# Ordering of the broadcast modulation tensor before the GpSimd weight preparation in the attention block

A Trainium2 kernel in raw Bass, reviewed for correctness before it was run.

## The reference

~~~python
import numpy as np
import jax
import jax.numpy as jnp
def _softmax(x, axis=-1):
    return jax.nn.softmax(x, axis=axis)
def _gelu(x):
    return jax.nn.gelu(x, approximate=True)
def _silu(x):
    return jax.nn.silu(x)
def _sigmoid(x):
    return jax.nn.sigmoid(x)
def _layernorm(x, axis=-1, eps=1e-05):
    m = jnp.mean(x, axis=axis, keepdims=True)
    v = jnp.var(x, axis=axis, keepdims=True)
    return (x - m) / jnp.sqrt(v + eps)
def _scatter_add(tgt, idx, src, axis=0):
    return tgt.at[idx].add(src)
def _segment_sum(src, seg, n):
    return jax.ops.segment_sum(src, seg, n)
kernel_name = 'mk_adaln_d1_jaxref_r4_3fa73c'
def setup_inputs(seed: int=0):
    np.random.seed(seed)
    _w = jnp.asarray
    def _L0_attn_setup():
        import jax, jax.numpy as jnp
        import numpy as np
        import math
        D_MODEL, N_HEADS, D_K, D_C, D_HR = (256, 8, 128, 32, 32)
        B, S = (4, 512)
        key = jax.random.key(seed)
        ks = jax.random.split(key, 17)
        def lin(k, fan_in, fan_out):
            lim = 1.0 / math.sqrt(fan_in)
            kw, kb = jax.random.split(k)
            W = jax.random.uniform(kw, (fan_in, fan_out), jnp.float32, -lim, lim)
            b = jax.random.uniform(kb, (fan_out,), jnp.float32, -lim, lim)
            return (W, b)
        W_DQ, b_DQ = lin(ks[0], D_MODEL, D_C)
        W_UQ, b_UQ = lin(ks[1], D_C, N_HEADS * D_K)
        W_DKV, b_DKV = lin(ks[2], D_MODEL, D_C)
        W_UK, b_UK = lin(ks[3], D_C, N_HEADS * D_K)
        W_UV, b_UV = lin(ks[4], D_C, N_HEADS * D_K)
        W_QR, b_QR = lin(ks[5], D_C, N_HEADS * D_HR)
        W_KR, b_KR = lin(ks[6], D_MODEL, D_HR)
        W_O, b_O = lin(ks[7], N_HEADS * D_K, D_MODEL)
        h_t = jax.random.normal(ks[8], (B, S, D_MODEL), jnp.float32)
        return {'h_t': h_t, 'W_DQ': W_DQ, 'b_DQ': b_DQ, 'W_UQ': W_UQ, 'b_UQ': b_UQ, 'W_DKV': W_DKV, 'b_DKV': b_DKV, 'W_UK': W_UK, 'b_UK': b_UK, 'W_UV': W_UV, 'b_UV': b_UV, 'W_QR': W_QR, 'b_QR': b_QR, 'W_KR': W_KR, 'b_KR': b_KR, 'W_O': W_O, 'b_O': b_O}
    _L0_attn_in = _L0_attn_setup()
    def _L0_ffn_setup():
        import math
        import jax, jax.numpy as jnp
        import numpy as np
        NUM_EXPERTS = 8
        CAPACITY_FACTOR = 1.5
        key = jax.random.key(seed)
        ks = jax.random.split(key, 4)
        B, T, D, F, E = (4, 512, 256, 1024, NUM_EXPERTS)
        scale = 0.02
        return {'x': jax.random.normal(ks[0], (B, T, D), dtype=jnp.float32), 'router_w': jax.random.normal(ks[1], (E, D), dtype=jnp.float32) * scale, 'w1': jax.random.normal(ks[2], (E, D, F), dtype=jnp.float32) * scale, 'b1': jnp.zeros((E, F), dtype=jnp.float32), 'w2': jax.random.normal(ks[3], (E, F, D), dtype=jnp.float32) * scale, 'b2': jnp.zeros((E, D), dtype=jnp.float32)}
    _L0_ffn_in = _L0_ffn_setup()
    _L0_c = _w((lambda *s: np.random.randn(*s).astype(np.float32) * 0.05)(4, 256))
    _L0_wmod = _w((lambda *s: np.random.randn(*s).astype(np.float32) * 0.05)(256, 6 * 256) * 256 ** (-0.5))
    _d = {'L0_attn_h_t': _L0_attn_in['h_t'], 'L0_attn_W_DQ': _L0_attn_in['W_DQ'], 'L0_attn_b_DQ': _L0_attn_in['b_DQ'], 'L0_attn_W_UQ': _L0_attn_in['W_UQ'], 'L0_attn_b_UQ': _L0_attn_in['b_UQ'], 'L0_attn_W_DKV': _L0_attn_in['W_DKV'], 'L0_attn_b_DKV': _L0_attn_in['b_DKV'], 'L0_attn_W_UK': _L0_attn_in['W_UK'], 'L0_attn_b_UK': _L0_attn_in['b_UK'], 'L0_attn_W_UV': _L0_attn_in['W_UV'], 'L0_attn_b_UV': _L0_attn_in['b_UV'], 'L0_attn_W_QR': _L0_attn_in['W_QR'], 'L0_attn_b_QR': _L0_attn_in['b_QR'], 'L0_attn_W_KR': _L0_attn_in['W_KR'], 'L0_attn_b_KR': _L0_attn_in['b_KR'], 'L0_attn_W_O': _L0_attn_in['W_O'], 'L0_attn_b_O': _L0_attn_in['b_O'], 'L0_ffn_router_w': _L0_ffn_in['router_w'], 'L0_ffn_w1': _L0_ffn_in['w1'], 'L0_ffn_b1': _L0_ffn_in['b1'], 'L0_ffn_w2': _L0_ffn_in['w2'], 'L0_ffn_b2': _L0_ffn_in['b2'], 'L0_c': _L0_c, 'L0_wmod': _L0_wmod}
    _x0 = _d['L0_attn_h_t']
    _d['L0_attn_h_t'] = jax.random.normal(jax.random.fold_in(jax.random.key(seed), 1), (4, 1024, 256), dtype=_x0.dtype)
    del _x0
    return _d
def reference(L0_attn_h_t, L0_attn_W_DQ, L0_attn_b_DQ, L0_attn_W_UQ, L0_attn_b_UQ, L0_attn_W_DKV, L0_attn_b_DKV, L0_attn_W_UK, L0_attn_b_UK, L0_attn_W_UV, L0_attn_b_UV, L0_attn_W_QR, L0_attn_b_QR, L0_attn_W_KR, L0_attn_b_KR, L0_attn_W_O, L0_attn_b_O, L0_ffn_router_w, L0_ffn_w1, L0_ffn_b1, L0_ffn_w2, L0_ffn_b2, L0_c, L0_wmod):
    def _L0_attn_ref(h_t, W_DQ, b_DQ, W_UQ, b_UQ, W_DKV, b_DKV, W_UK, b_UK, W_UV, b_UV, W_QR, b_QR, W_KR, b_KR, W_O, b_O):
        import jax, jax.numpy as jnp
        import numpy as np
        import math
        D_MODEL, N_HEADS, D_K, D_C, D_HR = (256, 8, 128, 32, 32)
        B, S = (4, 512)
        b, s, _ = h_t.shape
        c_q = h_t @ W_DQ + b_DQ
        c_kv = h_t @ W_DKV + b_DKV
        q_c = (c_q @ W_UQ + b_UQ).reshape(b, s, N_HEADS, D_K).transpose(0, 2, 1, 3)
        k_c = (c_kv @ W_UK + b_UK).reshape(b, s, N_HEADS, D_K).transpose(0, 2, 1, 3)
        v_c = (c_kv @ W_UV + b_UV).reshape(b, s, N_HEADS, D_K).transpose(0, 2, 1, 3)
        q_r = (c_q @ W_QR + b_QR).reshape(b, s, N_HEADS, D_HR).transpose(0, 2, 1, 3)
        k_r = (h_t @ W_KR + b_KR)[:, None, :, :]
        k_r = jnp.broadcast_to(k_r, (b, N_HEADS, s, D_HR))
        q = jnp.concatenate([q_c, q_r], axis=-1)
        k = jnp.concatenate([k_c, k_r], axis=-1)
        scale = 1.0 / math.sqrt(D_K + D_HR)
        scores = jnp.einsum('bhsd,bhtd->bhst', q, k) * scale
        attn = jax.nn.softmax(scores, axis=-1)
        o = jnp.einsum('bhst,bhtd->bhsd', attn, v_c)
        o = o.transpose(0, 2, 1, 3).reshape(b, s, N_HEADS * D_K)
        return o @ W_O + b_O
    def _L0_ffn_ref(x, router_w, w1, b1, w2, b2):
        import math
        import jax, jax.numpy as jnp
        import numpy as np
        NUM_EXPERTS = 8
        CAPACITY_FACTOR = 1.5
        B, T, D = x.shape
        E = router_w.shape[0]
        N = B * T
        C = max(math.ceil(CAPACITY_FACTOR * N / E), 1)
        x_flat = x.reshape(N, D)
        logits = x_flat @ router_w.T
        probs = jax.nn.softmax(logits, axis=-1)
        chosen_e = jnp.argmax(probs, axis=-1)
        chosen_p = jnp.max(probs, axis=-1)
        onehot = jax.nn.one_hot(chosen_e, E, dtype=jnp.float32)
        pos = jnp.take_along_axis(jnp.cumsum(onehot, axis=0), chosen_e[:, None], axis=1)[:, 0] - 1.0
        pos = pos.astype(jnp.int32)
        kept = pos < C
        pos_c = jnp.clip(pos, 0, C - 1)
        buf = jnp.zeros((E, C, D), dtype=x.dtype).at[chosen_e, pos_c].add(x_flat * kept[:, None].astype(x.dtype))
        h = jax.nn.gelu(jnp.einsum('ecd,edf->ecf', buf, w1) + b1[:, None, :], approximate=False)
        eo = jnp.einsum('ecf,efd->ecd', h, w2) + b2[:, None, :]
        y = eo[chosen_e, pos_c] * (chosen_p * kept.astype(x.dtype))[:, None]
        return y.reshape(B, T, D)
    x = L0_attn_h_t
    mod = (_silu(L0_c) @ L0_wmod).reshape(L0_c.shape[0], 6, 1, -1)
    sa, ca, ga, sb, cb, gb = (mod[:, 0], mod[:, 1], mod[:, 2], mod[:, 3], mod[:, 4], mod[:, 5])
    ga = (2 * (ga >= 0) - 1) * jnp.maximum(jnp.abs(ga), 0.25)
    gb = (2 * (gb >= 0) - 1) * jnp.maximum(jnp.abs(gb), 0.25)
    h = _layernorm(x, axis=-1) * (1 + ca) + sa
    x = x + ga * _L0_attn_ref(h, L0_attn_W_DQ, L0_attn_b_DQ, L0_attn_W_UQ, L0_attn_b_UQ, L0_attn_W_DKV, L0_attn_b_DKV, L0_attn_W_UK, L0_attn_b_UK, L0_attn_W_UV, L0_attn_b_UV, L0_attn_W_QR, L0_attn_b_QR, L0_attn_W_KR, L0_attn_b_KR, L0_attn_W_O, L0_attn_b_O)
    h = _layernorm(x, axis=-1) * (1 + cb) + sb
    x = x + gb * _L0_ffn_ref(h, L0_ffn_router_w, L0_ffn_w1, L0_ffn_b1, L0_ffn_w2, L0_ffn_b2)
    return x
_drawn_inputs = setup_inputs
def setup_inputs(seed=0):
    import zlib
    import numpy as np
    out = dict(_drawn_inputs(seed))
    spreads = {'L0_ffn_b1': (0.0, 0.8), 'L0_ffn_b2': (0.0, 2.0)}
    factors = {'L0_attn_W_DQ': 8.0,
     'L0_attn_b_DQ': 8.0,
     'L0_attn_W_UQ': 8.0,
     'L0_attn_b_UQ': 8.0,
     'L0_attn_W_DKV': 8.0,
     'L0_attn_b_DKV': 8.0,
     'L0_attn_W_UK': 8.0,
     'L0_attn_b_UK': 64.0,
     'L0_attn_W_UV': 8.0,
     'L0_attn_b_UV': 12.696,
     'L0_attn_W_QR': 8.0,
     'L0_attn_b_QR': 8.0,
     'L0_attn_W_KR': 8.0,
     'L0_attn_b_KR': 64.0,
     'L0_attn_W_O': 3.673,
     'L0_attn_b_O': 64.0,
     'L0_ffn_router_w': 7.843,
     'L0_ffn_w1': 8.0,
     'L0_ffn_w2': 8.0,
     'L0_c': 3.267,
     'L0_wmod': 3.277}
    for name, (base, spread) in spreads.items():
        noise = np.random.default_rng([zlib.crc32(name.encode()), seed]).standard_normal(out[name].shape)
        drawn = base * np.exp(spread * noise) if base else spread * noise
        out[name] = jnp.asarray(drawn.astype(out[name].dtype))
    for name, factor in factors.items():
        out[name] = (out[name] * factor).astype(out[name].dtype)
    return out
~~~

## The kernel before

This version failed with a data race:

~~~text
RaceCondition: Single-core race (core 0)
READ(mod) without proper synchronization with prior op WRITE(mod) that updates mod_in to 16, but this READ only waited on mod_in >= 0. The prior op is SDMA packets on HWDGE queue of SP (qSPDynamicHW) engines 0,1,2,3,4,5,6,7,8,9,10,11,12,13,14,15 (#26 on engine 0).
Prior Instruction I-80 :  SP DMACopy wait:S[gates_kept]>=16 out=[dt.float32@mod_set:[[4096, 128], [1, 4096]]] in=[dt.float32@kept_gates_set:[[0, 128], [1, 4096]]] queue=qSPDynamicHW mode=Copy oob_is_err=True cce_op=AluOpType.bypass single_packet=False ant_dge_precooked=True  update:S[mod_in]+=16
Current Instruction I-8951 :  PL TensorTensor out=[dt.float32@projb_set:[[2048, 128], [1, 512]]] in=[dt.float32@proj_set:[[512, 128], [1, 512]], dt.float32@mod_set:[[4096, 128], [0, 2], [1, 256]]] op=AluOpType.mult  update:S[scaled]++1
~~~

Parts that the change does not touch are left out, as marked.

~~~python
from contextlib import ExitStack
import numpy as np
import concourse.bass as bass
from concourse import mybir
fp32 = mybir.dt.float32
fp16 = mybir.dt.float16
bf16 = mybir.dt.bfloat16
i32 = mybir.dt.int32
u32 = mybir.dt.uint32
ALU = mybir.AluOpType
ACT = mybir.ActivationFunctionType
AX = mybir.AxisListType
P = 128
B, S, D = 4, 1024, 256
H, DK, DC, DR = 8, 128, 32, 32
E, F = 8, 1024
N = B * S
CAP = -(-3 * N // (2 * E))
KD = D // P
ST = S // P
NT = N // P
SLOTS = E * CAP
ET = CAP // P
FT = F // P
HALF = 512
LR = DC + DR
QROWS = 3 * DC + 2
SCALE = float(DK + DR) ** -0.5
EPS = 1e-5
VC = 2 * DC + 1
VP = 2 * DC + 2
BLOCKS = E * ET
KRING = 4
def adaln_block(nc, h_t, W_DQ, b_DQ, W_UQ, b_UQ, W_DKV, b_DKV, W_UK, b_UK, W_UV, b_UV, W_QR, b_QR,
# ... lines 35 to 37 left out
    token_rows = nc.dram_tensor("token_rows", [N, D], fp32).ap()
    token_tiles = token_rows.rearrange("(t p) d -> p t d", p=P)
    tbuf = nc.dram_tensor("tbuf", [N, 2 * D], fp32).ap()
    tbuf_tiles = tbuf.rearrange("(t p) d -> p t d", p=P)
    out_rows = out.rearrange("b s d -> (b s) d")
    kept_gates = nc.dram_tensor("kept_gates", [B, 4 * D], fp32).ap()
    ctx = ExitStack()
    with ctx:
        def sem(name):
            return ctx.enter_context(nc.semaphore(name))
        def sb(scope, name, shape, dt=fp32):
            return scope.enter_context(nc.sbuf_tensor(name, shape, dt))
        def ps(scope, name, shape, dt=fp32):
            return scope.enter_context(nc.psum_tensor(name, shape, dt))
# ... lines 52 to 56 left out
        GA, SB_, CB, GB = range(4)
# ... lines 58 to 78 left out
        KA = sb(inner, "KA", [P, N], fp16)
        CQ = sb(inner, "CQ", [QROWS + 1, 2, N], fp16)
        KX = sb(inner, "KX", [QROWS + 1, KRING, S], fp16)
        VV = sb(inner, "VV", [P, NT, VP], fp16)
        V32 = sb(inner, "V32", [P, NT, DC + 1])
        GH = sb(inner, "GH", [P, H, QROWS], fp16)
        GL = sb(inner, "GL", [P, H, QROWS], fp16)
# ... lines 86 to 88 left out
        projb = latents.enter_context(nc.sbuf_tensor("projb", [P, B, KD, D], fp32, side="right"))
        one = ExitStack()
        GROUP = 4
        NG = NT // GROUP
# ... lines 93 to 113 left out
        G = sb(one, "G", [P, H, QROWS])
# ... lines 115 to 142 left out
        gates_kept = sem("gates_kept")
        mod_in = sem("mod_in")
        ln_v = sem("ln_v")
        ln_var = sem("ln_var")
# ... lines 147 to 159 left out
        SHIFT, COLUMNS, GATES, UQ, UKV, PROJ, BIAS, FOLD, SIDE = 0, 1, 2, 4, 6, 7, 9, 10, 12
        GATE_STEPS = 5
# ... lines 162 to 170 left out
        with nc.Block() as block:
            @block.sync
            def _(sp):
# ... lines 174 to 200 left out
                sp.dma_start(mod[:].rearrange("p b m d -> p (b m d)"),
                             kept_gates.rearrange("(a b) n -> a (b n)", a=1).broadcast_to([P, B * 4 * D])).then_inc(mod_in, 16)
            @block.scalar
            def _(ac):
# ... lines 205 to 502 left out
                        for h in range(H):
                            mm(bank[:, 0:D], bvrep[:, h, :], wo[:, h, :], start=h == 0, stop=False)
                        last = mm(bank[:, 0:D], onesrow[:], bo[:], start=False, stop=True)
                    last.then_inc(side_ready, 1)
                te.wait_ge(const_p, 11)
                te.wait_ge(rows_in, 16 * 4)
                nc.tensor.transpose(t_ps[0][:, 0:96], rows[:], ident[0:96, 0:96]).then_inc(turned_rows, 1)
                te.wait_ge(silu_done, 1)
                te.wait_ge(mod_w_in, 16)
                side(SHIFT)
                turn(0)
                side(COLUMNS)
                side(GATES)
                turn(1)
                side(GATES + 1)
                side(UQ)
                latent(0, 0)
                side(UQ + 1)
                turn(2)
                side(UKV)
                latent(0, 1)
                turn(3)
                values(0)
                latent(1, 0)
                turn(4)
                side(PROJ)
                latent(1, 1)
                side(PROJ + 1)
                turn(5)
                values(1)
                side(BIAS)
                latent(2, 0)
                turn(6)
                latent(2, 1)
                side(FOLD)
                turn(7)
                side(FOLD + 1)
                values(2)
                latent(3, 0)
                latent(3, 1)
                values(3)
        one.close()
        two = inner
        o_n = latents.enter_context(nc.sbuf_tensor("o_n", [P, NT, D], fp32, side="right"))
        prob = sb(two, "prob", [P, ST, S])
        prob_top = prob[:].bitcast(bf16).rearrange("p k (s w) -> p k s w", w=2)[:, :, :, 1]
        prob_lo = sb(two, "prob_lo", [P, ST, S], fp16)
        part_max = sb(two, "part_max", [P, 2, ST, 2])
        raw = sb(two, "raw", [P, ST, VC - DC])
        rsum = sb(two, "rsum", [P, ST])
        both = sb(two, "both", [P, ST, DC])
        st_ps = [ps(two, f"st_ps{n}", [P, HALF]) for n in range(2)]
        x_ps = [ps(two, f"x_ps{n}", [P, HALF]) for n in range(3)]
        side_ps = ps(two, "side_ps", [P, HALF])
        acc_ps = ps(two, "acc_ps", [P, ST, P])
        scores_ready = sem("scores_ready")
        exp_done = sem("exp_done")
        sub_pool = sem("sub_pool")
        pv_done = sem("pv_done")
        smax_ready = sem("smax_ready")
        smax_done = sem("smax_done")
        max_done = sem("max_done")
        k_ready = sem("k_ready")
        kh_done = sem("kh_done")
        kl_done = sem("kl_done")
        copied = sem("copied")
        mrow_in = [sem(f"mrow_in{n}") for n in range(2)]
        raw_done = sem("raw_done")
        inverse = sem("inverse")
        summed = sem("summed")
        norm_done = sem("norm_done")
        HEADS = B * H
        HALVES = (0, 1)
        AHEAD = 4
        KEY_SLOTS = (1, 3)
        queries_of = CQ[0:QROWS, :, :].rearrange("c r (g t) -> c r g t", t=ST)
        def whole(n):
            return (3,) if n % 2 else (1, 6)
        def by_pool(n):
            return [k for k in range(ST) if k not in whole(n)]
        pool_before = [sum(len(by_pool(m)) for m in range(n)) for n in range(HEADS)]
        def slots():
            for p in range(-3, HEADS):
                for k in range(ST):
                    yield p, k
        def scores_of(p, k):
            return (p, k + AHEAD) if k + AHEAD < ST else (p + 1, k + AHEAD - ST)
        def is_head(n):
            return 0 <= n < HEADS
        with nc.Block() as block:
            @block.sync
            def _(sp):
                sp.dma_start(CQ[0:QROWS, 1, :], CQ[0:QROWS, 0, :]).then_inc(copied, 16)
                for n in range(HEADS):
                    b = n // H
                    sp.wait_ge(max_done, n + 1)
                    if n >= 2:
                        sp.wait_ge(scores_ready, 2 * ST * (n - 1))
                    sp.dma_start(CQ[QROWS:QROWS + 1, n % 2, b * S:(b + 1) * S].rearrange("a (g t) -> a g t", t=ST),
                                 mz[:, n % 2, :]).then_inc(mrow_in[n % 2], 16)
            @block.tensor
            def _(te):
                mm = nc.tensor.matmul
                def scores(n, k, f):
                    b = n // H
                    i = (n * ST + k) * 2 + f
                    if i >= 2:
                        te.wait_ge(exp_done, i - 1)
                    if k == 0 and f == 0:
                        te.wait_ge(mrow_in[n % 2], 16 * (n // 2 + 1))
                    mm(st_ps[i % 2][:], KX[:, n % KRING, k * P:(k + 1) * P],
                       CQ[:, n % 2, b * S + f * HALF:b * S + (f + 1) * HALF], start=True, stop=True).then_inc(scores_ready, 1)
                def maxima(n, j, f):
                    b = n // H
                    i = (n * ST + j) * 2 + f
                    if i >= 3:
                        te.wait_ge(smax_done, i - 2)
                    if j == 0 and f == 0:
                        te.wait_ge(kl_done, 2 * n + 2)
                        if n == 1:
                            te.wait_ge(copied, 16)
                    mm(x_ps[i % 3][:], queries_of[:, n % 2, b * P:(b + 1) * P, j],
                       KX[0:QROWS, n % KRING, f * HALF:(f + 1) * HALF], start=True, stop=True).then_inc(smax_ready, 1)
                def keys(n, f):
                    b, h = n // H, n % H
                    if 2 * n + f:
                        te.wait_ge(kl_done, 2 * n + f)
                    at = slice(b * S + f * HALF, b * S + (f + 1) * HALF)
                    mm(side_ps[0:QROWS, :], GH[:, h, :], KA[:, at], start=True, stop=False)
                    mm(side_ps[0:QROWS, :], GL[:, h, :], KA[:, at], start=False, stop=True).then_inc(k_ready, 1)
                def values(n, k):
                    b = n // H
                    if k == 0 and n:
                        te.wait_ge(summed, n)
                        te.wait_ge(raw_done, n)
                    if k in whole(n):
                        te.wait_ge(exp_done, (n * ST + k) * 2 + 2)
                        for q in range(ST):
                            last = mm(acc_ps[:, q, DC:VC], prob[:, k, q * P:(q + 1) * P], V32[:, b * ST + k, :],
                                      start=False, stop=False)
                        last.then_inc(pv_done, 1)
                        return
                    te.wait_ge(sub_pool, pool_before[n] + by_pool(n).index(k) + 1)
                    for q in range(ST):
                        for i, part in enumerate((prob_top, prob_lo)):
                            last = mm(acc_ps[:, q, 0:VC], part[:, k, q * P:(q + 1) * P], VV[:, b * ST + k, 0:VC],
                                      start=k == 0 and q % 4 == 0 and i == 0, stop=k == 7 and q % 4 == 3 and i == 1)
                    last.then_inc(pv_done, 1)
                for p, k in slots():
                    ns, ks = scores_of(p, k)
                    for f in HALVES:
                        if is_head(ns):
                            scores(ns, ks, f)
                        if f == 0 and k == ST - 1 and is_head(p):
                            values(p, k)
                        if is_head(p + 2):
                            maxima(p + 2, k, f)
                    if k in KEY_SLOTS and is_head(p + 3):
                        keys(p + 3, KEY_SLOTS.index(k))
                    if k < ST - 1 and is_head(p):
                        values(p, k)
            @block.scalar
            def _(ac):
                def exponential(n, k, f):
                    i = (n * ST + k) * 2 + f
                    ac.wait_ge(scores_ready, i + 1)
                    if n:
                        ac.wait_ge(pv_done, (n - 1) * ST + k + 1)
                    nc.scalar.activation(prob[:, k, f * HALF:(f + 1) * HALF], st_ps[i % 2][:], ACT.Exp).then_inc(exp_done, 1)
                def keys(n, f):
                    ac.wait_ge(k_ready, 2 * n + f + 1)
                    nc.scalar.activation(KX[0:QROWS, n % KRING, f * HALF:(f + 1) * HALF], side_ps[0:QROWS, :],
                                         ACT.Copy).then_inc(kh_done, 1)
                def out_of_psum(n):
                    ac.wait_ge(pv_done, (n + 1) * ST)
                    if n:
                        ac.wait_ge(summed, n)
                        ac.wait_ge(inverse, n)
                    nc.scalar.activation(raw[:], acc_ps[:, :, DC:VC], ACT.Copy).then_inc(raw_done, 1)
                for p, k in slots():
                    n, kk = scores_of(p, k)
                    for f in HALVES:
                        if is_head(n):
                            exponential(n, kk, f)
                        if f == 0 and k == ST - 1 and is_head(p):
                            out_of_psum(p)
                    if k in KEY_SLOTS and is_head(p + 3):
                        keys(p + 3, KEY_SLOTS.index(k))
            @block.gpsimd
            def _(pool):
                def subtract(n, k):
                    pool.wait_ge(exp_done, (n * ST + k) * 2 + 2)
                    nc.gpsimd.tensor_tensor(prob_lo[:, k, :], prob[:, k, :], prob_top[:, k, :],
                                            ALU.subtract).then_inc(sub_pool, 1)
                def normalise(n):
                    b, h = n // H, n % H
                    pool.wait_ge(summed, n + 1)
                    pool.wait_ge(inverse, n + 1)
                    nc.gpsimd.tensor_tensor(o_n[:, b * ST:(b + 1) * ST, h * DC:(h + 1) * DC], both[:],
                                            rsum[:].unsqueeze(2).broadcast_to([P, ST, DC]), ALU.mult).then_inc(norm_done, 1)
                for b in range(B):
                    prepare(pool, b)
                for p, k in slots():
                    n, kk = scores_of(p, k)
                    if is_head(n) and kk in by_pool(n):
                        subtract(n, kk)
                    if k == 0 and is_head(p - 1):
                        normalise(p - 1)
                normalise(HEADS - 1)
                pool.wait_ge(biased, B)
            @block.vector
            def _(v):
                def maxima(n, j, f):
                    v.wait_ge(smax_ready, (n * ST + j) * 2 + f + 1)
                    if j == 0 and f == 0 and n >= 2:
                        v.wait_ge(max_done, n - 1)
                    nc.vector.tensor_reduce(part_max[:, n % 2, j, f:f + 1], x_ps[((n * ST + j) * 2 + f) % 3][:],
                                            AX.X, ALU.max).then_inc(smax_done, 1)
                def whole_rows(n):
                    v.wait_ge(smax_done, 2 * ST * (n + 1))
                    if n >= 2:
                        v.wait_ge(mrow_in[n % 2], 16 * (n // 2))
                    nc.vector.tensor_reduce(mz[:, n % 2, :], part_max[:, n % 2], AX.X, ALU.max).then_inc(max_done, 1)
                def keys_low(n, f):
                    v.wait_ge(kh_done, 2 * n + f + 1)
                    at = KX[LR:QROWS - 1, n % KRING, f * HALF:(f + 1) * HALF]
                    nc.vector.tensor_tensor(at, side_ps[LR:QROWS - 1, :], at, ALU.subtract).then_inc(kl_done, 1)
                def add_halves(n):
                    v.wait_ge(pv_done, (n + 1) * ST)
                    v.wait_ge(raw_done, n + 1)
                    if n:
                        v.wait_ge(norm_done, n)
                    nc.vector.tensor_tensor(both[:], acc_ps[:, :, 0:DC], raw[:, :, 0:DC], ALU.add).then_inc(summed, 1)
                    nc.vector.reciprocal(rsum[:], raw[:, :, DC]).then_inc(inverse, 1)
                for p, k in slots():
                    if is_head(p + 2):
                        maxima(p + 2, k, 0)
                    if k == ST - 1 and is_head(p):
                        add_halves(p)
                    if is_head(p + 2):
                        maxima(p + 2, k, 1)
                        if k == ST - 1:
                            whole_rows(p + 2)
                    if k - 1 in KEY_SLOTS and is_head(p + 3):
                        keys_low(p + 3, KEY_SLOTS.index(k - 1))
        inner.close()
        four = ExitStack()
        w1f = sb(four, "w1f", [P, KD, F])
        w2f = sb(four, "w2f", [P, FT, D])
        w1h = sb(four, "w1h", [P, 2, KD, F], fp16)
        w1l = sb(four, "w1l", [P, 2, KD, F], fp16)
        w2h = sb(four, "w2h", [P, 2, FT, D], fp16)
        w2l = sb(four, "w2l", [P, 2, FT, D], fp16)
        w1_e = w1.rearrange("e (k p) f -> e p k f", p=P)
        w2_e = w2.rearrange("e (f p) d -> e p f d", p=P)
        w1_in = sem("w1_in")
        w2_in = sem("w2_in")
        w1_high = sem("w1_high")
        w2_high = sem("w2_high")
        w1_low = sem("w1_low")
        w2_low = sem("w2_low")
        tokens_out = sem("tokens_out")
        gates_out = [sem(f"gates_out{n}") for n in range(2)]
        rows_out = [sem(f"rows_out{b}") for b in range(B)]
        collected = sem("collected")
        xb_clear = sem("xb_clear")
        xb_in = [sem(f"xb_in{n}") for n in range(ET)]
        xb = sb(four, "xb", [P, ET, D])
        slot_token = sb(four, "slot_token", [P, BLOCKS], u32)
        def who(e, s):
            return slot_token[:, e * ET + s:e * ET + s + 1]
        def rows_of(e, s):
            nc.gpsimd.indirect_dma_start(
                out=xb[:, s, :], out_offset=None, in_=token_rows,
                in_offset=bass.IndirectOffsetOnAxis(ap=who(e, s), axis=0),
                bounds_check=N - 1, oob_is_err=False).then_inc(xb_in[s], 16)
        HS = 3 * ST
        three = ExitStack()
        stage = sb(three, "stage", [P, 2, KD, P])
        hs = sb(three, "hs", [P, HS, D])
        gb_row = sb(three, "gb_row", [P, 2, ST, D])
        hsT = sb(three, "hsT", [P, 2, KD, P])
        st3 = sb(three, "st3", [P, NT, 6])
        mv3 = sb(three, "mv3", [P, NT, 2])
        var3 = sb(three, "var3", [P, NT])
        rstd3 = sb(three, "rstd3", [P, NT])
        nmr3 = sb(three, "nmr3", [P, NT])
        top = sb(three, "top", [P, ST])
        below = sb(three, "below", [P, ST, E])
        ex = sb(three, "ex", [P, ST, E])
        ranked = sb(three, "ranked", [P, ST, E])
        best = sb(three, "best", [P, ST])
        onehot = sb(three, "onehot", [P, ST, E], fp16)
        seen = sb(three, "seen", [P, E])
        earlier = sb(three, "earlier", [P, E], fp16)
        picked = sb(three, "picked", [P, ST, E])
        pos = sb(three, "pos", [P, ST])
        start_of = sb(three, "start_of", [P, ST])
        kept = sb(three, "kept", [P, ST])
        slot_f = sb(three, "slot_f", [P, ST])
        moved = sb(three, "moved", [P, ST])
        total = sb(three, "total", [P, ST])
        to_slot = sb(three, "to_slot", [P, ST], i32)
        block_at = sb(three, "block_at", [P, ST], i32)
        lane_at = sb(three, "lane_at", [P, ST])
        block_hot = sb(three, "block_hot", [P, ST, BLOCKS], fp16)
        token_hot = sb(three, "token_hot", [P, 2, ST, BLOCKS], fp16)
        lane_hot = sb(three, "lane_hot", [P, ST, P], fp16)
        oT_ps = [ps(three, f"oT_ps{n}", [P, KD, P]) for n in range(2)]
        a_ps = [ps(three, f"a_ps{n}", [P, HALF]) for n in range(2)]
        tr_ps = [ps(three, f"tr_ps{n}", [P, KD, P]) for n in range(2)]
        lp_ps = [ps(three, f"lp_ps{n}", [P, 3, ST, E]) for n in range(2)]
        table_f = sb(three, "table_f", [P, 2, BLOCKS])
        o_turned = sem("o_turned")
        staged = sem("staged")
        projected = sem("projected")
        x1_done = sem("x1_done")
        stat3 = sem("stat3")
        mean3 = sem("mean3")
        var3_done = sem("var3_done")
        rstd3_done = sem("rstd3_done")
        shift3_done = sem("shift3_done")
        normal3 = sem("normal3")
        scaled3 = sem("scaled3")
        modulated = sem("modulated")
        turned = sem("turned")
        turned_out = sem("turned_out")
        logits = sem("logits")
        exps3 = sem("exps3")
        route = sem("route")
        pos_ready = sem("pos_ready")
        tabled = sem("tabled")
        weighted = sem("weighted")
        NROUTE = 22
        R_BELOW, R_ONEHOT, R_TOTAL, R_GATE, R_TOKENS = 2, 5, 14, 16, 22
        GROUP = 4
        NG = NT // GROUP
        SCALE_LAG, TURN_LAG, WEIGHT_LAG = 6, 8, 22
        def rounds():
            for g in range(NG + 3):
                for j in range(GROUP):
                    yield g, j, GROUP * g + j
        def routed_at(g):
            return g // 2 - 2 if g % 2 == 0 and g >= 4 else None
        def tabled_at(g):
            return g // 2 - 2 if g % 2 == 1 and g >= 5 else None
        with nc.Block() as block:
            @block.sync
            def _(sp):
                sp.dma_start(w1f[:], w1_e[0]).then_inc(w1_in, 16)
                sp.dma_start(w2f[:], w2_e[0]).then_inc(w2_in, 16)
                def gates(b):
                    sp.wait_ge(weighted, (b + 1) * ST)
                    sp.dma_start(tbuf_tiles[:, b * ST:(b + 1) * ST, D:2 * D], gb_row[:, b % 2, :, :]).then_inc(gates_out[b % 2], 16)
                for b in range(B):
                    tiles = slice(b * ST, (b + 1) * ST)
                    sp.wait_ge(x1_done, (b + 1) * ST)
                    sp.dma_start(out_tiles[:, tiles, :], x1[:, tiles, :]).then_inc(tokens_out, 16)
                    sp.dma_start(tbuf_tiles[:, tiles, 0:D], x1[:, tiles, :]).then_inc(tokens_out, 16)
                    if b >= 2:
                        gates(b - 2)
                    sp.wait_ge(modulated, (b + 1) * ST)
                    sp.dma_start(token_tiles[:, tiles, :], hs[:, b * ST % HS:b * ST % HS + ST, :]).then_inc(rows_out[b], 16)
                for b in range(B - 2, B):
                    gates(b)
            @block.scalar
            def _(ac):
                def stage_heads(n):
                    ac.wait_ge(o_turned, n + 1)
                    if n >= 2:
                        ac.wait_ge(projected, n - 1)
                    nc.scalar.activation(stage[:, n % 2, :, :], oT_ps[n % 2][:], ACT.Copy).then_inc(staged, 1)
                def normalise(n):
                    ac.wait_ge(shift3_done, n // GROUP + 1)
                    if n == HS:
                        ac.wait_ge(rows_out[0], 16)
                    nc.scalar.activation(hs[:, n % HS, :], x1[:, n, :], ACT.Identity, scale=rstd3[:, n:n + 1],
                                         bias=nmr3[:, n:n + 1]).then_inc(normal3, 1)
                def take_turned(n):
                    ac.wait_ge(turned, n + 1)
                    if n >= 2:
                        ac.wait_ge(logits, n - 1)
                    nc.scalar.activation(hsT[:, n % 2, :, :], tr_ps[n % 2][:], ACT.Copy).then_inc(turned_out, 1)
                def exponentials(b):
                    ac.wait_ge(route, b * NROUTE + R_BELOW)
                    if b:
                        ac.wait_ge(route, (b - 1) * NROUTE + R_TOTAL)
                    nc.scalar.activation(ex[:], below[:], ACT.Exp).then_inc(exps3, 1)
                def weight(n):
                    b = n // ST
                    ac.wait_ge(route, b * NROUTE + R_GATE)
                    if b >= 2:
                        ac.wait_ge(gates_out[b % 2], 16)
                    nc.scalar.activation(gb_row[:, b % 2, n % ST, :], mod[:, b, GB, :], ACT.Copy,
                                         scale=gate_of[:, n:n + 1]).then_inc(weighted, 1)
                stage_heads(0)
                for g, j, n in rounds():
                    if n + 1 < NT:
                        stage_heads(n + 1)
                    if 0 <= n - TURN_LAG - 1 < NT:
                        take_turned(n - TURN_LAG - 1)
# ... lines 904 to 932 left out
            def _(v):
                V = nc.vector
# ... lines 935 to 1138 left out
        NW = CAP // 2
        TURNS = KD * ET // 4
# ... lines 1141 to 1158 left out
        with nc.Block() as block:
# ... lines 1160 to 1264 left out
            def _(v):
                V = nc.vector
# ... lines 1267 to 1376 left out
NAMES = ["L0_attn_" + n for n in ("h_t", "W_DQ", "b_DQ", "W_UQ", "b_UQ", "W_DKV", "b_DKV", "W_UK", "b_UK", "W_UV",
                                  "b_UV", "W_QR", "b_QR", "W_KR", "b_KR", "W_O", "b_O")]
NAMES += ["L0_ffn_router_w", "L0_ffn_w1", "L0_ffn_b1", "L0_ffn_w2", "L0_ffn_b2", "L0_c", "L0_wmod"]
def kernel(**inputs):
# ... lines 1381 to 1384 left out
    for name in NAMES:
        a = np.ascontiguousarray(inputs[name])
        arrays["in_" + name] = a
        args.append(nc.dram_tensor("in_" + name, a.shape, mybir.dt.from_np(a.dtype), kind="ExternalInput").ap())
    result = nc.dram_tensor("out_0", (B, S, D), fp32, kind="ExternalOutput").ap()
# ... lines 1390 to 1393 left out
~~~

## The change

The modulation rows are written to the DRAM buffer `kept_gates` and read back by a broadcast DMA into `mod` at the end of the first block. That DMA may still be in flight when the attention block starts. GpSimd now waits for its completion semaphore before it scales the folded output projection by the attention gate for all four batches. The rest of the attention schedule stays as it was.

~~~diff
--- before.py
+++ after.py
@@ -699,8 +699,9 @@
                     pool.wait_ge(summed, n + 1)
                     pool.wait_ge(inverse, n + 1)
                     nc.gpsimd.tensor_tensor(o_n[:, b * ST:(b + 1) * ST, h * DC:(h + 1) * DC], both[:],
                                             rsum[:].unsqueeze(2).broadcast_to([P, ST, DC]), ALU.mult).then_inc(norm_done, 1)
+                pool.wait_ge(mod_in, 16)
                 for b in range(B):
                     prepare(pool, b)
                 for p, k in slots():
                     n, kk = scores_of(p, k)
~~~

## The check

The check is the build for the chip, then a run in the instruction-level simulator with its race detector on. The run must end, and the outputs must be finite and agree with the reference within bounds. The ways it can end:

A. it passes
B. a data race: two accesses to the same memory (SBUF, PSUM or DRAM) that nothing orders, a PSUM bank conflict among them
C. a semaphore race: a wait that different increments can meet, or an increment or clear that is not ordered with a wait and can change what the wait sees
D. deadlock or hang: instructions wait on each other for ever, whether the build finds the cycle, the simulator stops, or the run times out
E. NaN or inf turns up in an output or on the way
F. wrong values: finite, but they differ from the reference by more than the check allows
G. a read of memory that was never written or still holds another tile's data, or an access out of bounds
H. the build refuses the kernel: no space, an operand or instruction that the hardware rules do not allow, or a check of the builder such as low-precision accumulation
I. the chip stops the program with an error

## The review, before the run

**The reported race.** The writer of `mod` is a single SP DMA, `.then_inc(mod_in, 16)`. The reader is the multiply inside `prepare`, which runs on GpSimd at the start of the second block. The new `pool.wait_ge(mod_in, 16)` stands before `for b in range(B): prepare(pool, b)`, on the same engine, so it covers all four calls. The threshold is the full increment of the only DMA shown on `mod_in`. By the Trainium skill's page on DMA, only the full 16 means that all the data has landed. No other increment can meet this wait early.

**Can the wait hang?** The DMA is issued by SP in the first block behind `gates_kept>=16`. It uses nothing from the second block. GpSimd does nothing in the second block that SP needs before issuing it. `mod_in` is entered in `ctx`, so it is still live. No cycle.

**Other readers of `mod`.** This place deserves the least trust. In the third block, `weight` reads `mod[:, b, GB, :]` on ScalarE and waits only on `route` and sometimes `gates_out`. The `CB` and `SB_` readers are in lines left out. Their order must come from GpSimd's wait followed by the boundary between the blocks, or from hidden waits. The schedule already relies on such transitive order. For example, `subtract` overwrites `prob_lo` after waiting only on `exp_done`, and the earlier matmul readers are covered through ScalarE's `pv_done` wait.

**Hidden part of `prepare`.** The tool message shows `projb` = `proj` times `mod`, with `scaled` incremented. The later steps that raise `biased` are not shown. `pool.wait_ge(biased, B)` closes the engine's stream. The reported read conflict was on `mod`; none was reported on `proj`.

**GpSimd delay.** The four `prepare` calls come before the first `subtract`. TensorE waits on `sub_pool`, so a late DMA only delays the heads.

**Attention block, checked with numbers.**
- PSUM: `st_ps` 2, `x_ps` 3, `side_ps` 1 and `acc_ps` 2 make 8 banks.
- Accumulation: `start` is set at k = 0 for q = 0 and q = 4, once per `acc_ps` bank. Slot 0 is never in `whole(n)`, so the whole-precision matmuls with `start=False` come later. Slot 7 is never whole either, so the `stop` is reached.
- `prob` reuse: `exponential(n, k)` waits `pv_done` for head n-1, slot k. That matmul waited on `sub_pool` when GpSimd had read the slot.
- `mz` and `CQ`: `mrow_in` is split by parity. DMA n+2 follows `whole_rows(n+2)`, which waits for DMA n, so the counts cannot mix. The query row is overwritten only after `scores_ready` reaches 16(n-1).
- `KX`: ring of 4. The keys for p+3 replace head p-1, whose last scores were issued at slot (p-1, 3).
- `both`, `rsum` and `raw`: guarded by `norm_done`, `summed` and `inverse` in a chain that advances one head at a time.

**Memory.** `mod` outlives the blocks. The wait allocates nothing and touches no operand, so the build's space and operand rules are unaffected.

**Numerics.** The DMA carries fp32 unchanged. The order `GA, SB_, CB, GB = range(4)` matches columns 2 to 5 of the reference's six chunks. The wait makes the multiply use the finished gates. The earlier run stopped at the start of the attention block, so this version's later blocks give no evidence. An error in the omitted modulation or routing code is the main remaining risk after a second race.

Chances: A 0.77, B 0.09, C 0.01, D 0.03, E 0.01, F 0.06, G 0.02, H 0.01, I 0.00.

Forecast: A

## The result

The version passed the check. It also gave the right result on a Trainium2 chip.

## Why

**The `mod` read that failed before.** The two runs decide this. In the failing version the report names SP's copy into `mod` as the prior write. It names a GpSimd multiply as a read that "only waited on mod_in >= 0". The only edit is `pool.wait_ge(mod_in, 16)`, placed ahead of `for b in range(B):` and `prepare(pool, b)` on the same engine, and the new version passes.

**Why 16 is the right threshold.** The copy carries `.then_inc(mod_in, 16)` and the report says that it "updates mod_in to 16". It runs on engines 0 to 15. The Trainium skill's page "DMA: Bandwidth & Descriptors" says that an intermediate semaphore value does not tell which bytes have landed. A wait for 15 could leave one engine's share stale. A wait for 32 would hang if this copy is the semaphore's only source, which is all that the printed lines show. Neither was run.

**Why the block boundary was not enough.** The copy is the last printed statement of the first block's SP stream, and the failing read came in the second block. Passing from one block to the next therefore did not order a copy in flight with a later reader. The same wait after the `prepare` loop would leave the multiplies as exposed as before (not run).

**The source of the copy.** The report shows that the copy itself waits on `S[gates_kept]>=16`, and by its name that semaphore marks the finished write of `kept_gates` in DRAM; the write itself is in lines left out. No printed line makes the copy need anything from the second block. The copy stands in the first block and the new wait in the second, and no printed line makes the copy depend on GpSimd's second-block work, so the wait closes no cycle.

**Later readers of `mod`.** `weight` reads `mod[:, b, GB, :]` on ScalarE with no `mod_in` wait of its own. Printed lines still order it:
- GpSimd raises `sub_pool` only after the new wait, because every `subtract` follows the `prepare` loop.
- TensorE's `values(0, 0)` waits on `sub_pool`. Slot 0 is not in `whole(0) = (1, 6)`, and the required count is 0 + 0 + 1 = 1.
- Its last matmul raises `pv_done`, and ScalarE's `exponential(1, 0, f)` waits for `pv_done` to reach 1.
- VectorE's `add_halves(0)` waits for `pv_done` to reach 8.

All of this happens in the second block, before any third-block reader on those engines. Moving the wait to an engine that GpSimd does not wait on before `prepare` would have left GpSimd's own read unordered (not run).

**PSUM in the attention block.** All 8 banks are in use: 2 + 3 + 1 + 2.
- ScalarE and VectorE both read `acc_ps`. `v.wait_ge(raw_done, n + 1)` keeps them apart.
- TensorE's `values` writes the next head into `acc_ps` only after `te.wait_ge(summed, n)` and `te.wait_ge(raw_done, n)`.
- `start` falls on q = 0 and q = 4 at slot 0, once per bank. Setting it for every q would clear the other column groups' bits. On a chip, at slot 0 the second part of each q would still add onto its own first part, and earlier groups, whose bits would be cleared, would be overwritten at slot 1 or 2 (not run).

**Not settled.** The body of `prepare` and the readers of the `SB_` and `CB` parts are left out, so their waits are inferred from the pass. No run removes a single link of the `sub_pool` chain, so the runs do not show which ordering the race detector relied on in the third block. The cost of the wait was not measured.

## On a chip

A simulator pass leaves real timing open: the Trainium skill's page "PSUM — Partial Sum Buffer" says that colliding readers can get wrong data near the edge of an overlap even without an error. Here the chip run gave the right result, which is consistent with the printed `raw_done` and `summed` ordering but tests no single wait. How often the chip was run is not shown.

## The review in hindsight

The forecast was right. The deciding step was that the wait stands before the loop "on the same engine, so it covers all four calls", together with matching the threshold of 16 to the copy's single increment.

One step stopped short. The review said that order for the later `mod` readers "must come from GpSimd's wait followed by the boundary between the blocks, or from hidden waits". Printed lines offered a third way. `subtract` raises `sub_pool` after the new wait, `values(0, 0)` waits on it, and `exponential` and `add_halves` wait on `pv_done`. Following that chain would have closed the `weight` suspicion on ScalarE and the same question on VectorE without any hidden line. It would also have justified a smaller chance for B.

The review's remark about `prob_lo` already used this kind of transitive reasoning, so the tool for it was at hand. Its count of the PSUM banks and its statements on `KX`, `mz` and the `start` flags of `acc_ps` agree with the printed code.

## What to carry to other kernels

When a DMA issued near the end of one block feeds a reader in the next, look for a wait on its full completion count in the reading engine's own stream, ahead of the first read. The failing run shows that reaching the next block did not provide that order. After adding such a wait, list the other readers of the buffer and follow the semaphores that the waiting engine raises later: they may carry the order to the other engines.
